# A change to a kernel

A Trainium2 kernel in Tile for eight cores. Each change is traced through the code before it is run; then its result is given, and at the end why.

## The inputs

From the reference program:

~~~python
kernel_name = 'mk_prb_d1_jaxref_r8_b8db9f'
~~~

The reference program's inputs, by name, type and shape, before any split over the cores:

~~~text
L0_attn_x: bfloat16 [4, 512, 256]
L0_attn_Wq: bfloat16 [256, 256]
L0_attn_Wk: bfloat16 [256, 16]
L0_attn_Wv: bfloat16 [256, 16]
L0_attn_Wo: bfloat16 [256, 256]
L0_attn_bo: bfloat16 [256]
L0_ffn_router_w: bfloat16 [256, 64]
L0_ffn_router_bias: bfloat16 [64]
L0_ffn_wg: bfloat16 [64, 256, 64]
L0_ffn_wu: bfloat16 [64, 256, 64]
L0_ffn_wd: bfloat16 [64, 64, 256]
L0_ffn_swg: bfloat16 [2, 256, 256]
L0_ffn_swu: bfloat16 [2, 256, 256]
L0_ffn_swd: bfloat16 [2, 256, 256]
~~~

## The kernel

This version passes the check below.

~~~python
from contextlib import ExitStack
import numpy as np
import ml_dtypes
import concourse.bass as bass
import concourse.tile as tile
from concourse import mybir
from concourse.libnrt import (
    PhysicalAddress,
    get_dma_mask_from_physical,
    logical_to_physical_core_id,
)
F32 = mybir.dt.float32
BF16 = mybir.dt.bfloat16
ALU = mybir.AluOpType
ACTF = mybir.ActivationFunctionType
AX = mybir.AxisListType
BF = ml_dtypes.bfloat16
def input_shard_spec():
    return {
        "L0_attn_x": (("core_a", "core_b"), None, None),
        "L0_attn_Wq": (None, "hbm"),
        "L0_attn_Wo": ("hbm", None),
        "L0_ffn_wg": ("hbm", None, None),
        "L0_ffn_wu": ("hbm", None, None),
        "L0_ffn_wd": ("hbm", None, None),
        "L0_ffn_swg": ("hbm", None, None),
        "L0_ffn_swu": ("hbm", None, None),
        "L0_ffn_swd": ("hbm", None, None),
    }
def _constants():
    ident = np.eye(128, dtype=np.float32)
    q = np.arange(128)[:, None] % 64
    sel = (np.arange(64)[None, :] > q).astype(np.float32)
    kk = np.arange(128)[:, None]
    j = np.arange(64)[None, :]
    mask_t = np.where((kk > j) & (kk <= j + 64), 3e38, 0.0)
    before = np.zeros((128, 64), np.float32)
    before[17::32] = -1e9
    packed = np.concatenate([ident, sel, mask_t, before], axis=1).astype(BF)
    inv = np.exp(-np.log(np.float32(10000.0)) * (np.arange(0, 8, 2, dtype=np.float32) / 8)).astype(np.float32)
    pos = np.arange(512, dtype=np.float32)
    th = (pos[:, None] * inv[None, :]).astype(np.float64)
    c, s = np.cos(th), np.sin(th)
    tab = np.concatenate([c, c, np.ones((512, 8)), -s, s], axis=1).astype(np.float32)
    tab = tab.reshape(4, 128, 24).transpose(1, 0, 2).copy()
    return packed, tab
def kernel(tc: tile.TileContext, ins: dict, outs: list) -> None:
    nc = tc.nc
    x, Wq, Wk, Wv, Wo, bo = (ins["L0_attn_" + n] for n in ("x", "Wq", "Wk", "Wv", "Wo", "bo"))
    rw, rb, wg, wu, wd, swg, swu, swd = (
        ins["L0_ffn_" + n]
        for n in ("router_w", "router_bias", "wg", "wu", "wd", "swg", "swu", "swd")
    )
    out = outs[0]
    packed_np, tab_np = _constants()
    packed_d = nc.inline_tensor(packed_np, name="packed_c")
    tab_d = nc.inline_tensor(tab_np, name="rope_c")
    with (
        ExitStack() as ctx,
        tc.sbuf_pool(name="main", bufs=1) as mp,
        tc.sbuf_pool(name="ffn", bufs=3) as fp,
        tc.psum_pool(name="psf", bufs=4) as psf,
        tc.psum_pool(name="psa", bufs=4) as psa,
    ):
        def T(shape, dt, name):
            return mp.tile(shape, dt, name=name)
        E = mybir.EngineType
        ctx.enter_context(tc.manual_schedule(engines={E.PE, E.Activation, E.DVE, E.Pool}))
        mine = bass.ds((nc.vector.partition_id() % 2) * 32, 32)
        zero = T([128, 128], BF16, "zero")
        nc.gpsimd.memset(zero[:], 0.0)
        xs = T([128, 4, 256], BF16, "xs")
        consts = T([128, 320], BF16, "consts")
        wqk = T([128, 2, 144], BF16, "wqk")
        def load_x(eng, h):
            eng.dma_start(
                xs[:, 2 * h : 2 * h + 2, :],
                x[0, h * 256 : h * 256 + 256].rearrange("(i p) d -> p i d", p=128),
            )
        load_x(nc.sync, 0)
        nc.scalar.dma_start(consts[:], packed_d[:])
        load_x(nc.sync, 1)
        nc.scalar.dma_start(wqk[:, :, 0:128], Wq.rearrange("(p k) c -> p k c", k=2))
        nc.gpsimd.dma_start(wqk[:, :, 128:144], Wk.rearrange("(p k) c -> p k c", k=2))
        tab = T([128, 4, 24], F32, "tab")
        nc.gpsimd.dma_start(tab[:], tab_d[:])
        ident = consts[:, 0:128]
        sel = consts[:, 128:192].bitcast(mybir.dt.uint16)
        maskt = consts[:, 192:256]
        before = consts[:, 256:320]
        wr = T([128, 2, 64], BF16, "wr")
        nc.sync.dma_start(wr[:], rw.rearrange("(p k) e -> p k e", k=2))
        wv = T([128, 2, 16], BF16, "wv")
        nc.sync.dma_start(wv[:], Wv.rearrange("(p k) c -> p k c", k=2))
        rbt = T([128, 64], BF16, "rbt")
        nc.sync.dma_start(rbt[:], rb[:].partition_broadcast(128))
        me = nc.sync.partition_id()
        swg_s = T([128, 2, 256], BF16, "swg_s")
        swu_s = T([128, 2, 256], BF16, "swu_s")
        swd_s = T([128, 2, 256], BF16, "swd_s")
        wu_s = [T([128, 2, 16, 64], BF16, f"wu_s{a}") for a in range(2)]
        wg_s = [T([128, 2, 16, 64], BF16, f"wg_s{a}") for a in range(2)]
        wd_s = [T([128, 8, 256], BF16, f"wd_s{a}") for a in range(2)]
        wo_s = T([128, 256], BF16, "wo_s")
        bo_b = T([128, 256], BF16, "bo_b")
        nc.sync.dma_start(swu_s[:], swu[0].rearrange("(p k) h -> p k h", k=2))
        def load_up(dst, src, a):
            for k in range(2):
                nc.sync.dma_start(
                    dst[a][:, k, :, :],
                    src[a * 16 : a * 16 + 16].rearrange("e (p k) f -> k p e f", k=2)[k],
                )
        load_up(wu_s, wu, 0)
        load_up(wu_s, wu, 1)
        nc.sync.dma_start(bo_b[:], bo[:].partition_broadcast(128))
        nc.sync.dma_start(swg_s[:], swg[0].rearrange("(p k) h -> p k h", k=2))
        load_up(wg_s, wg, 0)
        load_up(wg_s, wg, 1)
        nc.sync.dma_start(wo_s[:], Wo[:, :])
        nc.sync.dma_start(swd_s[:], swd[0].rearrange("(s p) d -> p s d", p=128))
        for a in range(2):
            nc.sync.dma_start(
                wd_s[a][:],
                wd[a * 16 : a * 16 + 16].rearrange("e (fi t) d -> (e fi) t d", fi=8),
            )
        xnT = T([128, 2, 576], BF16, "xnT")
        qpad = T([128, 4, 8, 32], BF16, "qpad")
        kpad = T([128, 4, 4, 32], BF16, "kpad")
        mpad = T([128, 8, 4, 32], BF16, "mpad")
        kT = T([128, 576], BF16, "kT")
        vsb = T([128, 8, 20], BF16, "vsb")
        ones = T([128, 128], BF16, "ones")
        mhalf = T([128, 2], F32, "mhalf")
        warm = T([128, 2], F32, "warm")
        ra = [T([128, 2, 9, 16], F32, f"ra{ip}") for ip in range(2)]
        rbm = [T([128, 2, 9, 16], F32, f"rbm{ip}") for ip in range(2)]
        nc.gpsimd.memset(mhalf[:], -0.5)
        nc.scalar.activation(warm[:], mhalf[:], ACTF.Exp)
        nc.gpsimd.memset(ones[:], 1.0)
        nc.gpsimd.memset(xnT[:, :, 0:64], 0.0)
        nc.gpsimd.memset(vsb[:, :, 16:17], 1.0)
        nc.gpsimd.memset(qpad[:].bitcast(F32), 0.0)
        nc.gpsimd.memset(qpad[:, :, :, 17:18], 1.0)
        for ip in range(2):
            nc.gpsimd.memset(rbm[ip][:, :, :, 8:16], 0.0)
        nc.gpsimd.tensor_copy(kT[:, 0:64], before)
        nc.vector.memset(mpad[:], 0.0)
        nc.vector.memset(kpad[:], 0.0)
        nc.vector.memset(kpad[:, :, :, 16:17], 4.0)
        hot = psf.tile([128, 4, 128], F32, name="hot", tag="f")
        for _ in range(5):
            nc.tensor.matmul(
                hot[:], zero[:], zero[:].unsqueeze(1).to_broadcast([128, 4, 128]), start=True, stop=True
            )
        st = T([128, 4, 6], F32, "st")
        mv = T([128, 4, 2], F32, "mv")
        rstd = T([128, 4], F32, "rstd")
        nmr = T([128, 4], F32, "nmr")
        vpe = T([128, 4], F32, "vpe")
        negm = T([128, 4], F32, "negm")
        xn = T([128, 4, 256], BF16, "xn")
        xT = T([128, 2, 512], BF16, "xT")
        pcm = psa.tile([128, 144], F32, name="pcm", tag="sc")
        plg = psa.tile([128, 448], F32, name="plg", tag="sc")
        pv = plg[:, 320:448].rearrange("p (b d) -> p b d", d=16)
        plg = plg[:, 0:320].rearrange("p (i e) -> p i e", e=64)
        wqc = T([128, 2, 144], BF16, "wqc")
        wq_h = wqc[:].rearrange("p k (h d) -> p k h d", d=16)
        tabr = T([128, 4, 24], F32, "tabr")
        cT = [T([128, 512], BF16, f"cT{a}") for a in range(2)]
        pqs_ = []
        def turn(src, dst, off, ip):
            pt = psf.tile([128, 2, 2, 128], BF16, name="ptx", tag="f")
            for ii in range(2):
                for k in range(2):
                    nc.tensor.transpose(
                        pt[:, k, ii, :],
                        src[:, ip * 2 + ii, :].rearrange("p (d k) -> p k d", k=2)[:, k, :],
                        ident,
                    )
            nc.scalar.copy(
                dst[:, :, off + ip * 256 : off + 256 + ip * 256], pt[:].rearrange("p k i t -> p k (i t)")
            )
        def proj(ip):
            pq = psa.tile([128, 2, 216], F32, name="pq", tag="sc")
            pqs_.append(pq)
            for ii in range(2):
                i = ip * 2 + ii
                for k in range(2):
                    xk = xT[:, k, i * 128 : 128 + i * 128]
                    nc.tensor.matmul(
                        pq[:, ii, 0:144], xk, wqc[:, k, :],
                        start=ii + k == 0, stop=k == 1, skip_group_check=True,
                    )
                    nc.tensor.matmul(
                        pq[:, ii, 144:216].rearrange("p (h s d) -> p h s d", s=2, d=4),
                        xk,
                        wq_h[:, k, :, 0:8].rearrange("p h (s d) -> p h s d", s=2)[:, :, ::-1, :],
                        start=False, stop=k == 1, skip_group_check=True,
                    )
        def stats(h):
            hs = slice(2 * h, 2 * h + 2)
            for i in (2 * h, 2 * h + 1):
                nc.vector.bn_stats(st[:, i, :], xs[:, i, :])
            for i in (2 * h, 2 * h + 1):
                nc.vector.bn_aggr(mv[:, i, :], st[:, i, :])
            nc.vector.tensor_scalar(vpe[:, hs], mv[:, hs, 1], 1e-5, None, ALU.add)
            nc.gpsimd.tensor_tensor(rstd[:, hs], vpe[:, hs], mhalf[:], ALU.pow)
            nc.vector.tensor_scalar(negm[:, hs], mv[:, hs, 0], -1.0, None, ALU.mult)
            return nc.gpsimd.tensor_tensor(nmr[:, hs], negm[:, hs], rstd[:, hs], ALU.mult)
        def norm(i):
            nc.vector.tensor_scalar(
                xn[:, i, :], xs[:, i, :], mv[:, i, 0:1], rstd[:, i : i + 1], ALU.subtract, ALU.mult
            )
        def rope_scale(ip):
            il = slice(ip * 2, ip * 2 + 2)
            nc.vector.tensor_tensor(
                tabr[:, il, :], tab[:, il, :], rstd[:, il].unsqueeze(2).to_broadcast([128, 2, 24]), ALU.mult
            )
        def rope(ip):
            il = slice(ip * 2, ip * 2 + 2)
            pqa = pqs_[ip][:, :, 0:144].rearrange("p i (h d) -> p i h d", d=16)
            pqs = pqs_[ip][:, :, 144:216].rearrange("p i (h d) -> p i h d", d=8)
            nc.vector.tensor_tensor(
                ra[ip][:], pqa, tabr[:, il, 0:16].unsqueeze(2).to_broadcast([128, 2, 9, 16]), ALU.mult
            )
            nc.vector.tensor_tensor(
                rbm[ip][:, :, :, 0:8], pqs, tabr[:, il, 16:24].unsqueeze(2).to_broadcast([128, 2, 9, 8]), ALU.mult
            )
        def rope_add(ip):
            il = slice(ip * 2, ip * 2 + 2)
            nc.gpsimd.tensor_tensor(
                kpad[:, il, :, 0:16],
                ra[ip][:, :, 8:9, :].to_broadcast([128, 2, 4, 16]),
                rbm[ip][:, :, 8:9, :].to_broadcast([128, 2, 4, 16]),
                ALU.add,
            )
            nc.vector.tensor_tensor(
                qpad[:, il, :, 0:16], ra[ip][:, :, 0:8, :], rbm[ip][:, :, 0:8, :], ALU.add
            )
        def lhs(ws, sh, t, k):
            if t < 2:
                return sh[:, k, t * 128 : (t + 1) * 128]
            a, tt = divmod(t - 2, 8)
            return ws[a][:, k, :, :].rearrange("p e (fi t) -> p (e fi) t", fi=8)[:, :, tt]
        uT = [T([128, 512], BF16, f"uT{t}") for t in range(18)]
        hT = [T([128, 512], BF16, f"hT{t}") for t in range(18)]
        def up(t, cols=(0, 512), ks=(0, 1), pu=None, pool=None):
            if pu is None:
                pu = (pool or psf).tile([128, 512], F32, name="pu", tag="sc" if pool else "f")
            for k in ks:
                nc.tensor.matmul(
                    pu[:, cols[0] : cols[1]],
                    lhs(wu_s, swu_s, t, k), xnT[:, k, 64 + cols[0] : 64 + cols[1]],
                    start=k == 0, stop=k == 1,
                )
            return pu
        late = (7, 9, 11, 13, 15)
        def evac(t, pu):
            if t in late:
                nc.vector.tensor_tensor(uT[t][:], pu[:], cT[(t - 2) // 8][:], ALU.mult)
                return
            nc.scalar.copy(uT[t][:], pu[:])
        def weigh(t):
            nc.gpsimd.tensor_tensor(uT[t][:], uT[t][:], cT[(t - 2) // 8][:], ALU.mult)
        turn(xs, xT, 0, 0)
        stats(0)
        turn(xs, xT, 0, 1)
        for k in range(2):
            nc.tensor.matmul(pcm[:], ones[:], wqk[:, k, :], start=k == 0, stop=k == 1)
        for k in range(2):
            nc.tensor.matmul(plg[:, 4, :], ones[:], wr[:, k, :], start=k == 0, stop=k == 1)
        for i in range(4):
            for k in range(2):
                nc.tensor.matmul(
                    plg[:, i, :], xT[:, k, i * 128 : (i + 1) * 128], wr[:, k, :], start=k == 0, stop=k == 1
                )
        stats(1)
        norm(0)
        nc.scalar.activation(xn[:, 1, :], xs[:, 1, :], ACTF.Identity, bias=nmr[:, 1:2], scale=rstd[:, 1:2])
        lgs = T([128, 5, 64], F32, "lgs")
        nc.scalar.copy(lgs[:], plg)
        turn(xn, xnT, 64, 0)
        nc.vector.scalar_tensor_tensor(
            wqc[:], pcm[:].unsqueeze(1).to_broadcast([128, 2, 144]), -1.0 / 256.0, wqk[:], ALU.mult, ALU.add
        )
        rope_scale(0)
        norm(2)
        norm(3)
        rope_scale(1)
        proj(0)
        turn(xn, xnT, 64, 1)
        proj(1)
        S4 = [128, 4, 64]
        lg = T(S4, F32, "lg")
        lb = T(S4, F32, "lb")
        m8 = T([128, 4, 8], F32, "m8")
        nlmax = T([128, 4], F32, "nlmax")
        ex = T(S4, F32, "ex")
        den = T([128, 4], F32, "den")
        cdup = T([128, 4, 2, 16, 8], BF16, "cdup")
        nc.gpsimd.tensor_tensor(
            lb[:], lgs[:, 4:5, :].to_broadcast(S4), nmr[:].unsqueeze(2).to_broadcast(S4), ALU.mult
        )
        rope(0)
        rope_add(0)
        nc.gpsimd.tensor_tensor(lg[:], lgs[:, 0:4, :], rstd[:].unsqueeze(2).to_broadcast(S4), ALU.mult)
        rope(1)
        pus = [up(t, (0, 256)) for t in range(2)]
        qT1 = [T([128, 4, 128], BF16, f"qT1{h}") for h in range(2)]
        qT2 = [T([128, 4, 128], BF16, f"qT2{h}") for h in range(2)]
        def qh(i, j):
            return qpad[:, i, 4 * j : 4 * j + 4, :].rearrange("p h d -> p (h d)")
        def turn_q(hf):
            pool, tag = ((psa, "sc"), (psf, "f"))[hf]
            pt = pool.tile([128, 6, 128], BF16, name="ptq", tag=tag)
            for ii in range(2):
                nc.tensor.transpose(
                    pt[:, 4 + ii, :], kpad[:, hf * 2 + ii, :, :].rearrange("p r d -> p (r d)"), ident
                )
            for ii in range(2):
                for j in range(2):
                    nc.tensor.transpose(
                        pt[:, 2 * ii : 2 * ii + 2, j * 64 : j * 64 + 64], qh(hf * 2 + ii, j), ident
                    )
            dst = kT[:, 64 + hf * 256 : 320 + hf * 256]
            src = pt[:, 4:6, :].rearrange("p i t -> p (i t)")
            if hf == 0:
                nc.vector.tensor_scalar(dst, src, 0.25, None, ALU.mult)
                nc.vector.tensor_copy(qT1[hf][:], pt[:, 0:4, :])
            else:
                nc.scalar.mul(dst, src, 0.25)
                nc.scalar.copy(qT1[hf][:], pt[:, 0:4, :])
        def router_max():
            nc.vector.tensor_reduce(nlmax[:], lg[:], axis=AX.X, op=ALU.max, negate=True)
        def router_exp():
            nc.scalar.activation(ex[:], lg[:], ACTF.Exp)
        def router_top():
            for i in range(4):
                nc.vector.max(m8[:, i, :], lb[:, i, :])
            for i in range(4):
                nc.vector.scalar_tensor_tensor(
                    ex[:, i, :], lb[:, i, :], m8[:, i, 3:4], ex[:, i, :], ALU.is_ge, ALU.mult,
                    accum_out=den[:, i : i + 1],
                )
            nc.vector.reciprocal(den[:], den[:])
        def router_dup(tiles):
            for i in tiles:
                nc.vector.tensor_scalar(
                    cdup[:, i, :, :, :].rearrange("p a e f -> p (a e) f"),
                    ex[:, i, mine].unsqueeze(2).to_broadcast([128, 32, 8]),
                    den[:, i : i + 1], None, ALU.mult,
                )
        ptc_ = [None, None]
        def router_transpose(a):
            pt = ptc_[a] = psa.tile([128, 512], BF16, name="ptc", tag="sc")
            for i in range(4):
                nc.tensor.transpose(
                    pt[:, i * 128 : (i + 1) * 128],
                    cdup[:, i, a, :, :].rearrange("p e f -> p (e f)"),
                    ident,
                )
        def router_copy(a):
            nc.vector.tensor_copy(cT[a][:], ptc_[a][:])
        PT = [T([128, 4, 4, 128], BF16, f"PT{hf}") for hf in range(2)]
        asb = T([128, 8, 4, 16], BF16, "asb")
        aT = T([128, 512], BF16, "aT")
        ps_ = {}
        pst_ = {}
        def score(hf, gp):
            ps = ps_[hf, gp] = [psa.tile([128, 4, 128], F32, name="ps", tag="sc") for _ in range(2)]
            for bi in range(4):
                b = hf * 4 + bi
                for g in (gp, gp + 1):
                    nc.tensor.matmul(
                        ps[g - gp][:, bi, :],
                        qT1[hf][32 * g : 32 * g + 32, bi, :],
                        kT[32 * g : 32 * g + 32, b * 64 : b * 64 + 128],
                        start=True, stop=True,
                    )
        def merge(hf, gp):
            ps = ps_[hf, gp]
            for g in (gp, gp + 1):
                nc.vector.copy_predicated(
                    ps[g - gp][:, :, 64:128],
                    sel.unsqueeze(1).to_broadcast([128, 4, 64]),
                    ps[g - gp][:, :, 0:64],
                )
        def reduce(hf, gp):
            ps = ps_[hf, gp]
            for g in (gp, gp + 1):
                nc.vector.tensor_reduce(
                    mpad[:, hf * 4 : hf * 4 + 4, g, 16], ps[g - gp][:, :, 64:128],
                    axis=AX.X, op=ALU.max, negate=True,
                )
        ptm_ = [None, None]
        def fold_max(hf):
            pool, tag = ((psf, "f"), (psa, "sc"))[hf]
            pt = ptm_[hf] = pool.tile([128, 4, 128], BF16, name="ptm", tag=tag)
            for bi in range(4):
                nc.tensor.transpose(
                    pt[:, bi, :], mpad[:, hf * 4 + bi, :, :].rearrange("p g d -> p (g d)"), ident
                )
        def fold_add(hf):
            nc.vector.tensor_tensor(qT2[hf][:], ptm_[hf][:], qT1[hf][:], ALU.add)
        def probs_mm(hf, gp):
            ps = pst_[hf, gp] = [psa.tile([128, 4, 128], F32, name="pst", tag="sc") for _ in range(2)]
            for bi in range(4):
                b = hf * 4 + bi
                for g in (gp, gp + 1):
                    nc.tensor.matmul(
                        ps[g - gp][:, bi, :],
                        kT[32 * g : 32 * g + 32, b * 64 : b * 64 + 128],
                        qT2[hf][32 * g : 32 * g + 32, bi, :],
                        start=True, stop=True,
                    )
        def probs_exp(hf, gp):
            ps = pst_[hf, gp]
            for g in (gp, gp + 1):
                nc.scalar.activation(PT[hf][:, g, :, :], ps[g - gp][:], ACTF.Exp)
        def window(hf, gp):
            pr = PT[hf][:, gp : gp + 2, :, :].rearrange("p g b (j q) -> p (g b j) q", j=2)
            nc.vector.tensor_tensor(
                pr, pr, maskt.unsqueeze(1).to_broadcast([128, 16, 64]), ALU.min
            )
        po_ = [None, None]
        def attend(hf):
            po = po_[hf] = psa.tile([128, 4, 4, 17], F32, name="po", tag="sc")
            for bi in range(4):
                b = hf * 4 + bi
                for g in range(4):
                    nc.tensor.matmul(
                        po[:, bi, g, :], PT[hf][:, g, bi, :], vsb[:, b, 0:17], start=True, stop=True
                    )
        def attend_norm(hf):
            po = po_[hf]
            rec = T([128, 4, 4], F32, f"rec{hf}")
            nc.vector.reciprocal(rec[:], po[:, :, :, 16])
            nc.vector.tensor_tensor(
                asb[:, hf * 4 : hf * 4 + 4, :, :],
                po[:, :, :, 0:16],
                rec[:].unsqueeze(3).to_broadcast([128, 4, 4, 16]),
                ALU.mult,
            )
        pa_ = [None, None]
        def attend_turn(hf):
            pa = pa_[hf] = psa.tile([128, 4, 64], F32, name="pa", tag="sc")
            for bi in range(4):
                for j in range(2):
                    nc.tensor.matmul(
                        pa[64 * j : 64 * j + 64, bi, :],
                        asb[:, hf * 4 + bi, :, :].rearrange("p g d -> p (g d)"),
                        ident[:, 64 * j : 64 * j + 64],
                        start=True, stop=True,
                    )
        def attend_copy(hf):
            nc.scalar.copy(aT[:, hf * 256 : hf * 256 + 256], pa_[hf][:].rearrange("p b q -> p (b q)"))
        xh = T([128, 4, 256], F32, "xh")
        recv = [T([128, 8, 256], BF16, f"recv{i}") for i in range(4)]
        pgs = {}
        def gate(t, ks=(0, 1)):
            if 0 in ks:
                pool, tag = (psa, "sc") if t in (4, 5) else (psf, "f")
                pgs[t] = pool.tile([128, 512], F32, name="pg", tag=tag)
            for k in ks:
                nc.tensor.matmul(
                    pgs[t][:], lhs(wg_s, swg_s, t, k), xnT[:, k, 64:576], start=k == 0, stop=k == 1
                )
        def ups(*ts):
            for t in ts:
                evac(t, up(t))
        def values(bs):
            for b in bs:
                for k in range(2):
                    nc.tensor.matmul(
                        pv[:, b, :], xnT[:, k, b * 64 : b * 64 + 128], wv[:, k, :], start=k == 0, stop=k == 1
                    )
        values(range(4))
        turn_q(0)
        rope_add(1)
        nc.gpsimd.tensor_tensor(lg[:], lg[:], lb[:], ALU.add)
        nc.gpsimd.tensor_tensor(lb[:], lg[:], rbt[:].unsqueeze(1).to_broadcast(S4), ALU.add)
        for t in range(2):
            up(t, (256, 512), pu=pus[t])
        values(range(4, 8))
        nc.scalar.copy(vsb[:, :, 0:16], pv)
        evac(0, pus[0])
        evac(1, pus[1])
        def half(t):
            return up(t, ks=(0,))
        def rest(t, pu):
            evac(t, up(t, ks=(1,), pu=pu))
        pu2 = up(2)
        score(0, 0)
        score(0, 2)
        router_max()
        merge(0, 0)
        reduce(0, 0)
        turn_q(1)
        evac(2, pu2)
        nc.gpsimd.tensor_tensor(lg[:], lg[:], nlmax[:].unsqueeze(2).to_broadcast(S4), ALU.add)
        for i in range(2):
            nc.gpsimd.memset(recv[i][:, :, :].bitcast(F32), 0.0)
        merge(0, 2)
        reduce(0, 2)
        ups(3, 4)
        score(1, 0)
        merge(1, 0)
        ups(5)
        router_exp()
        ups(6)
        fold_max(0)
        fold_add(0)
        reduce(1, 0)
        router_top()
        ups(8)
        pu10 = half(10)
        probs_mm(0, 0)
        probs_exp(0, 0)
        rest(10, pu10)
        pu12 = up(12)
        probs_mm(0, 2)
        score(1, 2)
        merge(1, 2)
        reduce(1, 2)
        probs_exp(0, 2)
        evac(12, pu12)
        ups(14, 16, 17)
        for i in range(2, 4):
            nc.gpsimd.memset(recv[i][:, :, :].bitcast(F32), 0.0)
        for i in range(4):
            nc.gpsimd.tensor_tensor(xh[:, i, :], xs[:, i, :], bo_b[:], ALU.add)
        gate(0)
        fold_max(1)
        router_dup((0, 1))
        fold_add(1)
        router_dup((2, 3))
        gate(1)
        probs_mm(1, 0)
        probs_mm(1, 2)
        probs_exp(1, 0)
        probs_exp(1, 2)
        window(0, 0)
        window(0, 2)
        gate(2)
        gate(3, ks=(0,))
        router_transpose(0)
        gate(3, ks=(1,))
        router_transpose(1)
        router_copy(0)
        router_copy(1)
        for t in (2, 3, 4, 5, 6, 8, 10, 12, 14, 16, 17):
            weigh(t)
        attend(0)
        attend_norm(0)
        window(1, 0)
        window(1, 2)
        gate(4)
        gate(5)
        attend_turn(0)
        outv = out.rearrange("c (i p) d -> i p c d", p=128)
        recv = [recv0[:] for recv0 in recv]
        pieces = [(0, 0, 256), (1, 0, 256), (2, 0, 256), (3, 0, 128), (3, 128, 256)]
        with tc.collective(
            replica_groups=[list(range(8))],
            shared_outs=recv,
            sems=5,
        ) as cc:
            pos = {}
            def down(n, t):
                i, lo, hi = pieces[n]
                if t == 0:
                    pos[n] = psa.tile([128, 256], F32, name=f"pout{n}", tag="sc")
                w = swd_s[:, t, lo:hi] if t < 2 else wd_s[(t - 2) // 8][:, (t - 2) % 8, lo:hi]
                nc.tensor.matmul(
                    pos[n][:, lo:hi], hT[t][:, i * 128 : i * 128 + 128], w, start=t == 0, stop=False
                )
            def project(n):
                i, lo, hi = pieces[n]
                nc.tensor.matmul(
                    pos[n][:, lo:hi], aT[:, i * 128 : i * 128 + 128], wo_s[:, lo:hi], start=False, stop=True
                )
                nc.vector.scalar_tensor_tensor(
                    recv[i][:, 0, lo:hi], xh[:, i, lo:hi], 0.5, pos[n][:, lo:hi], ALU.mult, ALU.add
                )
            def exchange(first, ns):
                for arm in tc.SwitchCoreId([mybir.EngineType.Pool], n=128):
                    rank = arm.logical % 8
                    if rank == 0:
                        if first:
                            cc.wait_entry_barrier(synchronizes=[recv[3][:, 1:8, :]])
                        inc = 0
                        for r in range(1, 8):
                            src = logical_to_physical_core_id(arm.logical + r, arm.node_id_4)
                            inc += bin(get_dma_mask_from_physical(src, arm.pa.phys)).count("1")
                        for n in ns:
                            i, lo, hi = pieces[n]
                            cc.wait_inc(cc.sems[n], inc, acquire=[recv[i][:, 1:8, lo:hi]])
                    else:
                        dst = logical_to_physical_core_id(arm.logical - rank, arm.node_id_4)
                        pa = PhysicalAddress.from_phys(dst, node_id=arm.node_id_4)
                        for n in ns:
                            i, lo, hi = pieces[n]
                            cc.remote_dma(
                                recv[i][:, rank, lo:hi],
                                recv[i][:, 0, lo:hi],
                                remote_sem=cc.sems[n],
                                pid=pa.pnc,
                                routing_id=pa.rid,
                                dma_engine_mask=get_dma_mask_from_physical(arm.pa.phys, dst),
                            )
            fins = [T([128, 4, 256], BF16, f"fin{i}") for i in range(4)]
            def finish(n):
                i, lo, hi = pieces[n]
                r2 = recv[i].rearrange("p (c s) d -> p c s d", s=2)
                nc.vector.tensor_tensor(
                    fins[i][:, :, lo:hi], r2[:, :, 0, lo:hi], r2[:, :, 1, lo:hi], ALU.add
                )
                if hi == 256:
                    with tc.If(me == 0):
                        nc.sync.dma_start(outv[i], fins[i][:])
            def hidden(t):
                sg = fp.tile([128, 512], BF16, name="sg", tag="sg")
                nc.scalar.activation(sg[:], pgs[t][:], ACTF.Silu)
                nc.vector.tensor_tensor(hT[t][:], sg[:], uT[t][:], ALU.mult)
            extra = {7: 11, 9: 13, 11: 15}
            pu7 = up(7, pool=psa)
            hidden(0)
            attend_copy(0)
            gate(6)
            hidden(1)
            down(0, 0)
            hidden(2)
            pu9 = up(9)
            hidden(3)
            evac(7, pu7)
            down(0, 1)
            gate(7)
            hidden(4)
            attend(1)
            attend_norm(1)
            down(0, 2)
            gate(8)
            hidden(5)
            evac(9, pu9)
            for t in range(6, 18):
                if t > 8:
                    gate(t)
                if t == 8:
                    attend_turn(1)
                    attend_copy(1)
                hidden(t)
                if t in extra:
                    evac(extra[t], up(extra[t]))
                down(0, t - 3)
            for t in range(13):
                down(1, t)
            for t in range(15, 18):
                down(0, t)
            for t in range(13, 18):
                down(1, t)
            for n in range(5):
                if n > 1:
                    for t in range(18):
                        down(n, t)
                project(n)
                if n == 1:
                    exchange(True, (0, 1))
                if n == 2:
                    finish(0)
                if n == 3:
                    finish(1)
            exchange(False, (2, 3, 4))
            for n in (2, 3, 4):
                finish(n)
~~~

## The check

Each version is built for the chip and then run in the instruction-level simulator with its race detector on. The run must end, and the outputs must be finite and agree with the reference within bounds. A version can fail by a data race, a semaphore race, a deadlock, NaN or inf, wrong values, a read of memory that it has not written, or a refusal by the build. The simulator fills memory that was never written with NaN and refuses most reads of bytes that still belong to an earlier tile. Tile gives a tile its slot at its first write; tiles of one tag take their slots in the order in which the code first writes them, while other ready work may be reordered; a deadlock over slots is found when the kernel is built.

## Change 1, to the kernel above

~~~diff
--- before.py
+++ after.py
@@ -4,6 +4,7 @@
 import concourse.bass as bass
 import concourse.tile as tile
 from concourse import mybir
+from concourse.masks import make_identity
 from concourse.libnrt import (
     PhysicalAddress,
     get_dma_mask_from_physical,
@@ -28,7 +29,6 @@
         "L0_ffn_swd": ("hbm", None, None),
     }
 def _constants():
-    ident = np.eye(128, dtype=np.float32)
     q = np.arange(128)[:, None] % 64
     sel = (np.arange(64)[None, :] > q).astype(np.float32)
     kk = np.arange(128)[:, None]
@@ -36,7 +36,7 @@
     mask_t = np.where((kk > j) & (kk <= j + 64), 3e38, 0.0)
     before = np.zeros((128, 64), np.float32)
     before[17::32] = -1e9
-    packed = np.concatenate([ident, sel, mask_t, before], axis=1).astype(BF)
+    packed = np.concatenate([sel, mask_t, before], axis=1).astype(BF)
     inv = np.exp(-np.log(np.float32(10000.0)) * (np.arange(0, 8, 2, dtype=np.float32) / 8)).astype(np.float32)
     pos = np.arange(512, dtype=np.float32)
     th = (pos[:, None] * inv[None, :]).astype(np.float64)
@@ -70,7 +70,7 @@
         zero = T([128, 128], BF16, "zero")
         nc.gpsimd.memset(zero[:], 0.0)
         xs = T([128, 4, 256], BF16, "xs")
-        consts = T([128, 320], BF16, "consts")
+        consts = T([128, 192], BF16, "consts")
         wqk = T([128, 2, 144], BF16, "wqk")
         def load_x(eng, h):
             eng.dma_start(
@@ -78,22 +78,25 @@
                 x[0, h * 256 : h * 256 + 256].rearrange("(i p) d -> p i d", p=128),
             )
         load_x(nc.sync, 0)
-        nc.scalar.dma_start(consts[:], packed_d[:])
         load_x(nc.sync, 1)
         nc.scalar.dma_start(wqk[:, :, 0:128], Wq.rearrange("(p k) c -> p k c", k=2))
         nc.gpsimd.dma_start(wqk[:, :, 128:144], Wk.rearrange("(p k) c -> p k c", k=2))
-        tab = T([128, 4, 24], F32, "tab")
-        nc.gpsimd.dma_start(tab[:], tab_d[:])
-        ident = consts[:, 0:128]
-        sel = consts[:, 128:192].bitcast(mybir.dt.uint16)
-        maskt = consts[:, 192:256]
-        before = consts[:, 256:320]
+        ident_t = T([128, 128], BF16, "ident")
+        nc.gpsimd.memset(ident_t[:], 0.0)
+        make_identity(nc, ident_t[:], nomemset=True)
+        ident = ident_t[:]
+        sel = consts[:, 0:64].bitcast(mybir.dt.uint16)
+        maskt = consts[:, 64:128]
+        before = consts[:, 128:192]
         wr = T([128, 2, 64], BF16, "wr")
         nc.sync.dma_start(wr[:], rw.rearrange("(p k) e -> p k e", k=2))
+        tab = T([128, 4, 24], F32, "tab")
+        nc.sync.dma_start(tab[:], tab_d[:])
         wv = T([128, 2, 16], BF16, "wv")
         nc.sync.dma_start(wv[:], Wv.rearrange("(p k) c -> p k c", k=2))
         rbt = T([128, 64], BF16, "rbt")
-        nc.sync.dma_start(rbt[:], rb[:].partition_broadcast(128))
+        nc.gpsimd.dma_start(rbt[:], rb[:].partition_broadcast(128))
+        nc.gpsimd.dma_start(consts[:], packed_d[:])
         me = nc.sync.partition_id()
         swg_s = T([128, 2, 256], BF16, "swg_s")
         swu_s = T([128, 2, 256], BF16, "swu_s")
@@ -130,12 +133,10 @@
         kT = T([128, 576], BF16, "kT")
         vsb = T([128, 8, 20], BF16, "vsb")
         ones = T([128, 128], BF16, "ones")
-        mhalf = T([128, 2], F32, "mhalf")
         warm = T([128, 2], F32, "warm")
         ra = [T([128, 2, 9, 16], F32, f"ra{ip}") for ip in range(2)]
         rbm = [T([128, 2, 9, 16], F32, f"rbm{ip}") for ip in range(2)]
-        nc.gpsimd.memset(mhalf[:], -0.5)
-        nc.scalar.activation(warm[:], mhalf[:], ACTF.Exp)
+        nc.scalar.activation(warm[:], zero[:, 0:2], ACTF.Exp)
         nc.gpsimd.memset(ones[:], 1.0)
         nc.gpsimd.memset(xnT[:, :, 0:64], 0.0)
         nc.gpsimd.memset(vsb[:, :, 16:17], 1.0)
@@ -143,7 +144,6 @@
         nc.gpsimd.memset(qpad[:, :, :, 17:18], 1.0)
         for ip in range(2):
             nc.gpsimd.memset(rbm[ip][:, :, :, 8:16], 0.0)
-        nc.gpsimd.tensor_copy(kT[:, 0:64], before)
         nc.vector.memset(mpad[:], 0.0)
         nc.vector.memset(kpad[:], 0.0)
         nc.vector.memset(kpad[:, :, :, 16:17], 4.0)
@@ -156,7 +156,6 @@
         mv = T([128, 4, 2], F32, "mv")
         rstd = T([128, 4], F32, "rstd")
         nmr = T([128, 4], F32, "nmr")
-        vpe = T([128, 4], F32, "vpe")
         negm = T([128, 4], F32, "negm")
         xn = T([128, 4, 256], BF16, "xn")
         xT = T([128, 2, 512], BF16, "xT")
@@ -198,16 +197,16 @@
                         wq_h[:, k, :, 0:8].rearrange("p h (s d) -> p h s d", s=2)[:, :, ::-1, :],
                         start=False, stop=k == 1, skip_group_check=True,
                     )
-        def stats(h):
-            hs = slice(2 * h, 2 * h + 2)
+        def bn(h):
             for i in (2 * h, 2 * h + 1):
                 nc.vector.bn_stats(st[:, i, :], xs[:, i, :])
             for i in (2 * h, 2 * h + 1):
                 nc.vector.bn_aggr(mv[:, i, :], st[:, i, :])
-            nc.vector.tensor_scalar(vpe[:, hs], mv[:, hs, 1], 1e-5, None, ALU.add)
-            nc.gpsimd.tensor_tensor(rstd[:, hs], vpe[:, hs], mhalf[:], ALU.pow)
+        def scales(h):
+            hs = slice(2 * h, 2 * h + 2)
+            nc.gpsimd.tensor_scalar(rstd[:, hs], mv[:, hs, 1], 1e-5, -0.5, ALU.add, ALU.pow)
             nc.vector.tensor_scalar(negm[:, hs], mv[:, hs, 0], -1.0, None, ALU.mult)
-            return nc.gpsimd.tensor_tensor(nmr[:, hs], negm[:, hs], rstd[:, hs], ALU.mult)
+            nc.gpsimd.tensor_tensor(nmr[:, hs], negm[:, hs], rstd[:, hs], ALU.mult)
         def norm(i):
             nc.vector.tensor_scalar(
                 xn[:, i, :], xs[:, i, :], mv[:, i, 0:1], rstd[:, i : i + 1], ALU.subtract, ALU.mult
@@ -264,7 +263,8 @@
         def weigh(t):
             nc.gpsimd.tensor_tensor(uT[t][:], uT[t][:], cT[(t - 2) // 8][:], ALU.mult)
         turn(xs, xT, 0, 0)
-        stats(0)
+        bn(0)
+        scales(0)
         turn(xs, xT, 0, 1)
         for k in range(2):
             nc.tensor.matmul(pcm[:], ones[:], wqk[:, k, :], start=k == 0, stop=k == 1)
@@ -275,8 +275,9 @@
                 nc.tensor.matmul(
                     plg[:, i, :], xT[:, k, i * 128 : (i + 1) * 128], wr[:, k, :], start=k == 0, stop=k == 1
                 )
-        stats(1)
+        bn(1)
         norm(0)
+        scales(1)
         nc.scalar.activation(xn[:, 1, :], xs[:, 1, :], ACTF.Identity, bias=nmr[:, 1:2], scale=rstd[:, 1:2])
         lgs = T([128, 5, 64], F32, "lgs")
         nc.scalar.copy(lgs[:], plg)
@@ -303,6 +304,7 @@
             lb[:], lgs[:, 4:5, :].to_broadcast(S4), nmr[:].unsqueeze(2).to_broadcast(S4), ALU.mult
         )
         rope(0)
+        nc.gpsimd.tensor_copy(kT[:, 0:64], before)
         rope_add(0)
         nc.gpsimd.tensor_tensor(lg[:], lgs[:, 0:4, :], rstd[:].unsqueeze(2).to_broadcast(S4), ALU.mult)
         rope(1)
~~~

### Trace

1. The diff, hunk by hunk.
- Import of `make_identity` from `concourse.masks`.
- `_constants`: `ident` dropped; `packed` is now sel, mask_t, before, 64 columns each.
- `consts` shrinks from [128, 320] to [128, 192]; its load moves from the scalar queue to the gpsimd queue, after `rbt`.
- New tile `ident_t`, tile name "ident", [128, 128] BF16: a Pool memset to 0, then `make_identity(nc, ident_t[:], nomemset=True)`.
- `sel`, `maskt`, `before` re-indexed to 0:64, 64:128, 128:192.
- `tab` load moves to sync; `rbt` load moves to gpsimd.
- `mhalf` removed; `warm` now reads `zero[:, 0:2]`.
- The `kT[:, 0:64]` copy moves after `rope(0)`.
- `vpe` removed; `stats` splits into `bn` and `scales`; rstd becomes one gpsimd `tensor_scalar` with add and pow.
- Call order becomes `bn(1)`, `norm(0)`, `scales(1)`.

2. Constants layout. The concatenation `[sel, mask_t, before]` has widths 64+64+64 = 192, matching `T([128, 192], BF16, "consts")`. The `sel` slice 0:64 bitcast to uint16 keeps 64 elements of 2 bytes. `maskt` 64:128 is mask_t, and `before` 128:192 is the -1e9 rows. `packed_d` is [128, 192], so the DMA shapes agree. No index is off.

3. Names left behind. `mhalf` was read in `warm` and in the pow; both are replaced. `vpe` was read only in `stats`; it is gone. `stats(` was called with 0 and 1; both calls are replaced. The local `ident` in `_constants` is no longer used there. `ident` in `kernel` is now `ident_t[:]`, an access pattern. Its uses are `ident` as a transpose operand and `ident[:, 64 * j : 64 * j + 64]` in `attend_turn`; both work on an access pattern of [128, 128], as the former `consts[:, 0:128]` did.

4. Does the identity get its ones? `nc.gpsimd.memset(ident_t[:], 0.0)` writes all 128 columns; `make_identity` with `nomemset=True` then has only the diagonal to fill. The helper's body is not printed. Its name and the argument say that it skips its own memset, which the line before supplies. The operation runs presumably on Pool. A same-engine pair through SBUF needs care: the Trainium skill's GPSIMD page says consecutive Pool instructions do not form a barrier between the cores, yet each core serves its own 16 partitions. Memset and diagonal fill touch the same partitions in the same core, and Tile tracks the WAW dependence on `ident_t` besides. The readers are PE transposes, a RAW dependence on a tile. Closed as far as the printed lines go.

5. Manual schedule: `tc.manual_schedule(engines={E.PE, E.Activation, E.DVE, E.Pool})` keeps those engines in code order. Could the new order form a cycle? The Pool order is: memset zero, Wk DMA, ident memset, identity, rbt DMA, consts DMA, memsets of ones, xnT, vsb, qpad, rbm, then rstd(0), nmr(0), rstd(1), nmr(1), lb, the kT copy, rope_add(0), lg. The DMA issues wait on nothing earlier in the kernel. The kT copy waits for the consts DMA, issued long before. The lb product waits for `lgs`, an ACT copy.
ACT order: warm, xT turn 0, xT turn 1, the Identity activation on xn 1, lgs. The Identity activation waits for nmr[:, 1:2], written by `scales(0)`, ahead of it on Pool. The turn copies wait for PE transposes, which wait for ident and xs. No backward edge appears.

6. DVE order: bn(0), negm(0), bn(1), norm(0), negm(1). `norm(0)` waits for rstd(0) on Pool, which needs mv(0) from bn(0). Then rstd(1) on Pool needs mv(1) from bn(1), issued before norm(0). Then nmr(1) needs negm(1), after norm(0), which needs only rstd(0). Pool issues rstd(0), nmr(0), rstd(1), nmr(1); nmr(0) needs negm(0), before bn(1). Chain order is consistent, so no deadlock.

7. Is the fused op legal and equal? `nc.gpsimd.tensor_scalar(rstd[:, hs], mv[:, hs, 1], 1e-5, -0.5, ALU.add, ALU.pow)` gives (var+1e-5)^-0.5. `mv[:, hs, 1]` is [128, 2] with step 2 and fp32, in SBUF; the output is [128, 2]. Both operands are SBUF, so the no-PSUM rule for GpSimd is met. Before, DVE took the same strided input for the add, and Pool ran `pow` in tensor_tensor. The scalar order op0 = add with 1e-5, op1 = pow with -0.5 follows the signature used in `norm`, `ALU.subtract, ALU.mult` with two scalars. Two immediates are fp32. The Trainium skill does not list pow on GpSimd's tensor_scalar, but the passing line used ALU.pow on that engine. Finite: the base is at least 1e-5.

8. `warm` reads `zero[:, 0:2]`, BF16, memset on Pool as the first instruction. exp(0) = 1 into an fp32 tile that nobody reads. Bytes written before the read.

9. The dtypes of moved DMAs. A cast needs the gpsimd queue by the Trainium skill's DMA page. The inputs come from `setup_float32`, yet every bf16 tile, for instance `xs`, is loaded by `nc.sync`, so the arrays reach the kernel as BF16. `tab` is F32 from an F32 inline tensor, so sync needs no cast. `consts` BF16 from BF16; `rbt` either way is legal on gpsimd.

10. The late `kT[:, 0:64]` write: who reads it first? `score(0, 0)` with b = 0 reads kT columns 0:128, after `turn_q(0)`. The copy is traced after `rope(0)`, well before. `turn_q` writes from column 64 on, disjoint. `sel` is first read in `merge(0, 0)`, `maskt` in `window(0, 0)`, `rbt` in the lb add; each is a tracked RAW on a DMA.

11. PE reads of ident: the first transposes in `turn(xs, xT, 0, 0)` follow the hot matmuls on `zero`. PSUM tags "f" and "sc" keep their tiles and order. SBUF changes by -256 bytes in consts and +256 in ident, less mhalf and vpe; no growth.

12. Weighing. No ordering is lost, since every moved access is on a Tile-tracked tile and each traced engine order is acyclic. The riskiest new access is PE's read of `ident_t`, closed by the memset and `make_identity` traced before it; the fused add-pow is the second, equal in value to the old pair. The residual doubt is the unseen helper and the build's acceptance of the Pool op. The forecast is a pass.

Verdict before the run: it passes the check (chance of passing: 86 in 100).

### Result

The version was refused by the build.

~~~text
AssertionError: tensor_scalar on nc.gpsimd: op0=add and op1=pow must each be one of bypass, add, subtract, mult, max, min, is_equal, is_gt, is_ge, is_le, is_lt, the Pool engine's TENSOR_SCALAR op set (neuron-cc: NCC_IXCG966 "Instruction engine check failed (Pool)"; a bit-vector op pair is a Vector-engine-only form there, NCC_IBIR766). not_equal and the bit-vector ops run on nc.vector.tensor_scalar; divide, pow, mod and abs_max on neither engine's tensor_scalar
~~~

## Trying a fix

The build refuses `tensor_scalar` on `nc.gpsimd` with `op0=add` and `op1=pow`: its list for the Pool engine holds `add` but not `pow`, and the message excludes `pow` from both engines' `tensor_scalar`. The only printed gpsimd `tensor_scalar` is the rstd line in `scales`, first traced at `scales(0)`. The change set this off when it fused the vector add into `vpe` and the gpsimd `tensor_tensor` with `ALU.pow` against `mhalf`. Step 7 inferred legality from that other instruction form. This repair supplies -0.5 as a tensor and var + 1e-5 as the base, so `mhalf`, its memset and `vpe` return. Moving the fused line to `nc.vector` would be no cure. No other printed `tensor_scalar` uses `pow`, so the rest of the change stays.

~~~diff
--- before.py
+++ after.py
@@ -134,7 +134,9 @@
         vsb = T([128, 8, 20], BF16, "vsb")
         ones = T([128, 128], BF16, "ones")
+        mhalf = T([128, 2], F32, "mhalf")
         warm = T([128, 2], F32, "warm")
         ra = [T([128, 2, 9, 16], F32, f"ra{ip}") for ip in range(2)]
         rbm = [T([128, 2, 9, 16], F32, f"rbm{ip}") for ip in range(2)]
+        nc.gpsimd.memset(mhalf[:], -0.5)
         nc.scalar.activation(warm[:], zero[:, 0:2], ACTF.Exp)
         nc.gpsimd.memset(ones[:], 1.0)
@@ -157,4 +159,5 @@
         rstd = T([128, 4], F32, "rstd")
         nmr = T([128, 4], F32, "nmr")
+        vpe = T([128, 4], F32, "vpe")
         negm = T([128, 4], F32, "negm")
         xn = T([128, 4, 256], BF16, "xn")
@@ -205,5 +208,6 @@
         def scales(h):
             hs = slice(2 * h, 2 * h + 2)
-            nc.gpsimd.tensor_scalar(rstd[:, hs], mv[:, hs, 1], 1e-5, -0.5, ALU.add, ALU.pow)
+            nc.vector.tensor_scalar(vpe[:, hs], mv[:, hs, 1], 1e-5, None, ALU.add)
+            nc.gpsimd.tensor_tensor(rstd[:, hs], vpe[:, hs], mhalf[:], ALU.pow)
             nc.vector.tensor_scalar(negm[:, hs], mv[:, hs, 0], -1.0, None, ALU.mult)
             nc.gpsimd.tensor_tensor(nmr[:, hs], negm[:, hs], rstd[:, hs], ALU.mult)
~~~

The add and the power take the forms that the passing kernel built, with both operands [128, 2] and F32. The added tiles take 8 and 16 bytes per partition before padding, as they did there. On DVE, the second `vpe` write now follows `norm(0)`, which waits only for the first rstd, so no cycle forms. The refusal came after `make_identity` was traced; what remains is a fault in its values or in later scheduling, a modest risk. Chance of passing: 90 in 100.

The patched version passed the check.

The run confirms that the build accepts the add and the power as two instructions, and that the change's identity, moved loads and reordered calls pass the check; the patched version was not run on a chip. The patch cures the fault. It gives up the fused rstd line and the removal of `mhalf` and `vpe`. The second rstd's base now queues on DVE behind `norm(0)`. No other printed line needs mending.

## Why change 1 failed

The rule comes from the message: an operation is legal for an instruction on an engine, so an operation pair is judged by that instruction's own set. Operand shapes, memory and order play no part in it. Before the change the power ran as a Pool `tensor_tensor` with a tensor exponent, and the Vector engine's `tensor_scalar` held a lone add, two forms that the build accepted.

On a chip. The build refuses this version, so no program exists and nothing reaches a chip.

The trace in hindsight. Step 7 went wrong. It asked "Is the fused op legal and equal?" and closed with "the passing line used ALU.pow on that engine." That carried legality from `tensor_tensor` to `tensor_scalar`, two instructions whose allowed operations were never shown to be the same. The diff showed the warning: the removed code reached the power with an `mhalf` tile as the exponent and a separate add before it. The exact list is not printed before the message; knowing the Pool instruction's set settles the line. Step 12 named "the build's acceptance of the Pool op" as residual doubt, yet ranked the read of `ident_t` above it.

Step 6 holds: its finding of no cycle stands. Step 9 says too much with "every bf16 tile, for instance `xs`, is loaded by `nc.sync`": `wqk` is loaded by `nc.scalar` and `nc.gpsimd`. Its conclusion for `rbt` is not affected, since `rbt` was loaded by `nc.sync` before the change. Step 5 lists the identity among Pool's work, and step 4 says "presumably on Pool"; the helper's body is not printed, but the patched version keeps that call and passes.

To carry over. When a change moves an operation into another instruction or onto another engine, as here a pow from `tensor_tensor` into a two-operation `tensor_scalar`, check each operation against the set that the instruction allows on that engine; acceptance in another instruction on the same engine does not carry over.
